# A change to a kernel

A Trainium2 kernel in Tile. Each change is traced through the code before it is run; then its result is given, and at the end why.

## The inputs

From the reference program:

~~~python
kernel_name = 'mk_cond_seq_d4_seqx_r8_4514a8'
~~~

The reference program's inputs, by name, type and shape:

~~~text
x: float32 [32, 128, 144]
cond_1152: float32 [32, 144]
L0_cond_w_mod: float32 [144, 864]
L0_cond_b_mod: float32 [864]
L0_cond_w_qkv: float32 [144, 432]
L0_cond_b_qkv: float32 [432]
L0_cond_g_q: float32 [9]
L0_cond_g_k: float32 [9]
L0_cond_w_proj: float32 [144, 144]
L0_cond_b_proj: float32 [144]
L0_cond_w1: float32 [144, 576]
L0_cond_b1: float32 [576]
L0_cond_w2: float32 [576, 144]
L0_cond_b2: float32 [144]
L1_cond_P: float32 [144, 64]
L1_cond_W: float32 [2016, 144]
L1_cond_b: float32 [2016]
L2_cond_W_qkv: float32 [144, 432]
L2_cond_b_qkv: float32 [432]
L2_cond_W_proj: float32 [144, 144]
L2_cond_b_proj: float32 [144]
L2_cond_W_fc1: float32 [144, 576]
L2_cond_b_fc1: float32 [576]
L2_cond_W_fc2: float32 [576, 144]
L2_cond_b_fc2: float32 [144]
L2_cond_W_ada: float32 [144, 864]
L2_cond_b_ada: float32 [864]
L3_cond_w_adaln: float32 [144, 864]
L3_cond_b_adaln: float32 [864]
L3_cond_w_qkv: float32 [144, 432]
L3_cond_b_qkv: float32 [432]
L3_cond_w_proj: float32 [144, 144]
L3_cond_b_proj: float32 [144]
L3_cond_w_gate: float32 [144, 4]
L3_cond_w1: float32 [4, 144, 576]
L3_cond_b1: float32 [4, 576]
L3_cond_w2: float32 [4, 576, 144]
L3_cond_b2: float32 [4, 144]
~~~

## The kernel

This version passes the check below. Parts that the changes do not touch are left out, as marked.

~~~python
from collections import defaultdict
from contextlib import ExitStack
import concourse.bass as bass
import concourse.tile as tile
from concourse import mybir
from concourse._compat import with_exitstack
F32 = mybir.dt.float32
U32 = mybir.dt.uint32
I32 = mybir.dt.int32
AF = mybir.ActivationFunctionType
ALU = mybir.AluOpType
AX = mybir.AxisListType
PSUM = bass.MemoryType.PSUM
DRAM = bass.MemoryType.DRAM
B, T, C = 32, 128, 144
KH = C // 2
CM, CR = 128, 16
NH, HD = 16, 9
FF = 4 * C
NFC = 5
# ... lines 21 to 31 stand in the diff
NSQ = 18
NSQ1 = 4
KP = 80
NB2 = B // 2
SH_A, SH_M, SC_A, SC_M = range(4)
MODC = 4 * (CM + 32)
SLOT = 16
ONE = HD
RSQRT = 0x5F3759DF
TINY = 2.0**-60
MASKED = 2.0**90
ROWS = (0, 2, 1, 3)
K_ID, K_MASK, K_TRI, K_UNIT, K_SU, K_I2, K_SGN = 0, 128, 130, 194, 258, 402, 546
K_THR = K_SGN + D
K_WTS = K_THR + 2 * NSQ
K_ONES = K_WTS + 2 * NSQ
K_END = K_ONES + D
@with_exitstack
def tile_kernel(ctx: ExitStack, tc: tile.TileContext, a: dict, out: bass.AP):
    nc = tc.nc
    ctx.enter_context(tc.manual_schedule())
    const = ctx.enter_context(tc.tile_pool(name="const", bufs=1))
    small = ctx.enter_context(tc.tile_pool(name="small", bufs=4))
    work = ctx.enter_context(tc.tile_pool(name="work", bufs=2))
    dram = ctx.enter_context(tc.tile_pool(name="dram", bufs=1, space=DRAM))
    ps_o = ctx.enter_context(tc.tile_pool(name="ps_o", bufs=1, space=PSUM))
    ps_m = ctx.enter_context(tc.tile_pool(name="ps_m", bufs=7, space=PSUM))
    def bank(shape, name):
        n = 1
        for s in shape[1:]:
            n *= s
        t = ps_m.tile([128, 512], F32, tag="m", name=name)
        v = t[: shape[0], :n]
        if len(shape) == 3:
            v = v.rearrange("p (a b) -> p a b", b=shape[2])
        elif len(shape) == 4:
            v = v.rearrange("p (a b c) -> p a b c", b=shape[2], c=shape[3])
        return v
    cst = const.tile([128, K_END], F32, name="cst")
    ident = cst[:, K_ID : K_ID + 128]
    rmask = cst[:, K_MASK : K_MASK + 2]
    x_sb = const.tile([128, B, C], F32, name="x_sb")
    def load_x(g):
        nc.sync.dma_start(
            x_sb[:, g * G : (g + 1) * G, :],
            a["x"][g * G : (g + 1) * G].rearrange("b t c -> t b c"),
        )
    def load(pool, name, q=None):
        t = pool.tile(list(a[name].shape), F32, name=name)
        (q or nc.sync).dma_start(t, a[name])
# ... lines 82 to 87 stand in the diff
    pe = prep.enter_context(tc.tile_pool(name="prep_expm", bufs=1))
    pw34 = pe.tile([128, 2, NB2, D], F32, name="pow34")
    def mat(name, tag=None):
        tag = tag or name
        if tag in ("pow1", "pow2"):
            at0 = MLP_COLS + 1024 * (tag == "pow2")
            return mlps[:, at0 : at0 + 1024].rearrange("p (b d) -> p b d", d=D)
        if tag in ("pow3", "pow4"):
            return pw34[:, int(tag == "pow4")]
        if tag in ("hi", "even_lo"):
            at0 = 4 + 2 * (tag == "hi")
            t = hid[:, at0 : at0 + 2].rearrange("p a i t -> p (a i t)")
            return t.rearrange("p (b d) -> p b d", d=D)
        return pe.tile([128, NB2, D], F32, tag=tag, name=name)
    def load_wmod(l, tags):
        w = []
        for k, tag in enumerate(tags):
            t = mat(f"{l}_wmod{k}", tag).rearrange("p b d -> p (b d)")[:KP, : MODC + 2 * C]
            nc.sync.dma_start(t, a[f"{l}_wmod"][:, k, :])
            w.append(t)
        return w
    cond = pp.tile([B, C], F32, name="cond")
    at = pp.tile([128, C + D], F32, name="at")
    nc.sync.dma_start(cond, a["cond"])
    nc.scalar.dma_start(cst[:, :K_UNIT], a["consts"][:, :K_UNIT])
    nc.scalar.dma_start(at[:, C:], a["consts"][:, K_UNIT:K_SU])
    nc.gpsimd.memset(at[D:, :C], 0.0)
# ... lines 115 to 127 left out
    def views(t, n1, n2):
        p = Block()
        p.w1, p.w1R = t[:, : n1 * 128], t[:, n1 * 128 : n1 * 256]
        p.w2 = t[:, n1 * 256 : n1 * 256 + n2 * C].rearrange("p (m c) -> p m c", c=C)
        return p
# ... lines 133 to 155 left out
    half = const.tile([128, 1], F32, name="half")
    nc.vector.memset(half, 0.5)
    before = const.tile([128, E, E], F32, name="before")
# ... lines 159 to 163 left out
    def ring(shape, name, n, fill):
        bufs = []
# ... lines 166 to 170 left out
        def take():
# ... lines 172 to 174 left out
    def zeros(t):
        nc.gpsimd.memset(t, 0.0)
    def fill_v(t):
        nc.gpsimd.memset(t, 0.0)
        tv = t.rearrange("p (q r) s -> p q r s", r=2)
# ... lines 180 to 199 left out
    def rows4(i):
        return slice(32 * i, 32 * i + 32)
    gates = dram.tile([3, 2, B * C], F32, name="gates")
    modM, modR = [], []
    def modulations(n):
# ... lines 205 to 207 left out
        ps = bank([128, 8, B], f"ps_mod{n}")
        for c in range(8):
            at0 = (c % 4) * (CM + 32)
            for r in range(1 if c < 4 else 4):
                m, at1 = (CM, at0) if c < 4 else (32, at0 + CM)
                for k in range(2):
                    rows = slice(0, KH + k)
# ... lines 215 to 224 left out
    def layer_gates(n):
        w = w_mods[n]
        psg = bank([B, 2, C], f"ps_gate{n}")
        for c in range(2):
            for k in range(2):
                rows = slice(0, KH + k)
# ... lines 231 to 240 left out
    def load_gates(layer, g, n):
        t = work.tile([128, G, C], F32, tag=f"gates{n}", name=f"gates_{layer}_{g}_{n}")
        nc.sync.dma_start(
            t.rearrange("p b c -> p (b c)"),
            gates[layer, n, g * G * C : (g + 1) * G * C].partition_broadcast(128),
        )
        return t
# ... lines 248 to 252 left out
    def prep_qr():
        ala = pq.tile([128, D], F32, name="ala")
        tri = cst[:, K_TRI : K_TRI + D]
        for j in range(D):
# ... lines 257 to 262 left out
            row = small.tile([128, C + 1], F32, tag="qrr", name=f"qrr{j}", bufs=2)
            s = small.tile([128, 8], F32, tag="qr", name=f"qr{j}")
            d, n2, nrm, den, rec = (s[:, i : i + 1] for i in range(5))
# ... lines 266 to 301 left out
        ps = bank([D, D], "ps_yr")
# ... lines 303 to 306 left out
        ps = bank([128, C + 1], "ps_uT")
        for h in range(2):
            rows = slice(h * D, (h + 1) * D)
# ... lines 310 to 319 left out
        ps = bank([128, 2, D], "ps_u")
# ... lines 321 to 324 left out
    def prep_expm():
# ... lines 326 to 335 left out
        for t in range(2):
            ps = bank([128, 512], f"ps_a{t}")
            for k in range(2):
                rows = slice(0, KH + k)
# ... lines 340 to 367 left out
        nc.vector.tensor_reduce(rs_, am, AX.X, ALU.add, apply_absolute_value=True)
        yield
        ps = bank([NB2, 2, D], "ps_norm")
# ... lines 371 to 398 left out
        ps = bank([128, NB2, NSQ + 1], "ps_vals")
        ones = cst[:NB2, K_ONES : K_ONES + D]
# ... lines 401 to 404 left out
        more = pe.tile([1, 1], mybir.dt.int32, name="more")
# ... lines 406 to 510 left out
    st = defaultdict(dict)
    gr = defaultdict(dict)
    def of(s):
        layer, b = divmod(s, B)
        return layer, b, (layer, b // G), b % G
# ... lines 516 to 520 left out
            bs = small.tile([128, 6], F32, tag="st", name=f"st_{kind}_{s}")
# ... lines 522 to 540 left out
        layer, b, g, i = of(s)
# ... lines 542 to 546 left out
        sh, sc = (SH_A, SC_A) if kind == "a" else (SH_M, SC_M)
        ps = bank([128, 2, T], f"ps_hT_{kind}_{s}")
# ... lines 549 to 561 left out
    def by_token(g, kind, i0, n, w, wR, name, rest_first=False):
# ... lines 563 to 572 left out
        ps = bank([128, n, w.shape[1]], f"{name}_{i0}")
# ... lines 574 to 615 left out
    def qk0_project(s):
        layer, b, g, i = of(s)
        ps = by_token0(g, i, 1, L0.wqk, L0.wqkR, f"ps_qk_{g[1]}")[:, 0, :]
        raw = work.tile(QS, F32, tag="qkraw", name=f"qkraw_{s}")
        sq = work.tile(QS, F32, tag="qksq", name=f"qksq_{s}", bufs=1)
# ... lines 621 to 649 left out
    def qk0_T(s):
        layer, b, g, i = of(s)
# ... lines 652 to 654 left out
        ps = bank([128, 4, T], f"ps_qkT_{s}")
# ... lines 656 to 662 left out
    def values(g, i0, n, rest_first=False):
        p = PARAMS[g[0]]
        if g[0] == 0:
            ps = by_token0(g, i0, n, p.wv, p.wvR, f"ps_v_{g[1]}")
            pss, copy = [ps.rearrange("p b c -> p (b c)")], nc.scalar.copy
        else:
            pss = yield from by_token(g, "a", i0, n, p.wv, p.wvR, f"ps_v_{g[0]}_{g[1]}", rest_first)
            copy = nc.vector.tensor_copy
        pair = take_v()
# ... lines 672 to 674 left out
        for i, ps in enumerate(pss):
            v = pair[:, 2 * m * i : 2 * m * (i + 1), :].rearrange("p (q r) s -> p q (r s)", r=2)
            src = ps.rearrange("p (q r d) -> p q r d", r=2, d=HD)
# ... lines 678 to 682 left out
    def largest(s):
        layer, b, g, i = of(s)
# ... lines 685 to 690 left out
    def scores(s, w, n):
        mm = ([], [])
        if s is not None:
            layer, b, g, i = of(s)
# ... lines 695 to 699 left out
            for t in range(2):
                for e in range(2):
                    rows = rows4(2 * n + e)
                    o = ps[e].rearrange("p (r t k) -> p r t k", r=2, t=2)[:, :, t, :]
                    mm[0].append((o, qT[rows, t, cols], kT[rows, :, t, cols]))
        if w is not None:
            layer, b, g, i = of(w)
# ... lines 707 to 709 left out
            for k in range(4):
                for e in range(2):
                    rows = rows4(2 * (1 - n) + e)
                    mm[1].append((pw[e][:, k * T : (k + 1) * T], kT[rows, k, cols], q2[rows, k % 2, :]))
        order = []
# ... lines 715 to 718 left out
        if s is not None:
            nmv = st[s]["nm"].rearrange("p (q s) -> p q s", s=SLOT)
            for e, view in enumerate(ps):
                at0 = 4 * n + 2 * e
# ... lines 723 to 747 left out
        on = work.tile([128, 2, T], F32, tag="on", name=f"on_{s}")
        nc.scalar.copy(on, po)
        st[s]["on"] = on
    def sums(s):
        po = st[s]["ot"][:, : 2 * T].rearrange("p (t q) -> p t q", t=2)
        for t in range(2):
            nc.tensor.transpose(po[:, t, :], st[s]["on"][:, t, :], ident)
        den = po.rearrange("p t (s c) -> p t s c", c=SLOT)[:, :, :, ONE]
# ... lines 756 to 761 left out
        on = st[s].pop("on").rearrange("p t q -> p (t q)")
# ... lines 763 to 779 left out
        nc.vector.tensor_tensor(oT, st[s].pop("on"), po, ALU.mult)
        st[s]["oT"] = oT
    sums_later = []
    def residual(b, ps, gate, name, later=False):
        def add():
            nc.gpsimd.tensor_tensor(x_sb[:, b, :], x_sb[:, b, :], t, ALU.add)
# ... lines 786 to 791 left out
    def project_out(s):
        layer, b, g, i = of(s)
        oT, w = st[s].pop("oT"), PARAMS[layer].wproj
        ps = bank([128, C], f"ps_pj_{s}")
# ... lines 796 to 798 left out
    def fc1(g, p, name, m, to, rest_first):
        hM, hR = gr[g]["hM_m"], gr[g]["hR_m"]
        pss = [bank([128, G, T], f"ps_h_{name}_{m + i}") for i in range(len(to))]
        cols = [slice(128 * (m + i), 128 * (m + i) + 128) for i in range(len(to))]
        tiles = [rows4((m + i) % 3) for i in range(len(to))]
        yield from both(
            [(ps, p.w1[:, c], hM) for ps, c in zip(pss, cols)],
            [(ps, p.w1R[r, c], hR[r]) for ps, c, r in zip(pss, cols, tiles)],
            rest_first,
        )
        t = small.tile([128, 1], F32, tag="gelu", name=f"gelu_{name}_{m}", bufs=1)
        nc.scalar.activation(t, half, AF.Gelu_apprx_tanh)
        for ps, i in zip(pss, to):
            n = 64 if g[0] < 2 and i == SHARED else 128
            nc.scalar.activation(hid[:n, i], ps[:n], AF.Gelu_apprx_tanh)
    def fc2(g, w2, i, first, name):
        ps = bank([128, C], f"ps_f_{name}")
        for m in range(NFC):
            at0 = first + m if m < NFC - 1 else SHARED
# ... lines 818 to 823 left out
        ps = fc2(g, MLPS[g[0]].w2, i, 0, f"{g[0]}_{b}")
        residual(b, ps, gr[g]["gm"][:, i, :], f"m_{g[0]}_{b}")
    def rotate_T(n):
        xM = work.tile([128, G, T], F32, tag="xM", name=f"xM_{n}", bufs=1)
        xR = work.tile([128, G, T], F32, tag="xR", name=f"xR_{n}", bufs=1)
        ps = bank([128, G, T], f"ps_xT_{n}")
        for i in range(G):
            nc.tensor.transpose(ps[:, i, :], x_sb[:, n * G + i, :CM], ident)
        nc.scalar.copy(xM, ps)
        ps = bank([128, G, T], f"ps_xR_{n}")
        for i in range(G):
            xr = take_xr()
            nc.gpsimd.tensor_copy(xr[:, :CR], x_sb[:, n * G + i, CM:])
            nc.tensor.transpose(ps[:, i, :], xr, ident)
        nc.scalar.copy(xR, ps)
        gr["rot", n] = xM, xR
    def rotate_in(n):
        xM, xR = gr.pop(("rot", n))
        ps = bank([128, 2, T], f"ps_z_{n}")
        for u, x in ((uM, xM), (uR, xR)):
            for h in range(2):
                nc.tensor.matmul(
                    ps[h * D : (h + 1) * D], u, x[:, 2 * h : 2 * h + 2, :],
                    start=u is uM, stop=u is uR,
                )
        zT = work.tile([128, 8, T], F32, tag="pr", name=f"zT_{n}", bufs=4)[:, :2, :]
        nc.scalar.copy(zT, ps)
        gr["rot", n] = zT
    def rotate(n):
        zT = gr.pop(("rot", n))
        for i in (0, 2, 1, 3):
            b, rows = n * G + i, slice(i // 2 * D, i // 2 * D + D)
            ps = bank([128, C], f"ps_d_{b}")
            nc.tensor.matmul(
# ... lines 858 to 863 stand in the diff
        ps = bank([128, T], f"ps_g_{g[1]}")
        for w, h in ((L3.wgate, hM), (L3.wgateR, hR)):
            for i in range(G):
                nc.tensor.matmul(ps[rows4(i)], w, h[:, i, :], start=h is hM, stop=h is hR)
        lgT = late.tile([128, T], F32, tag="lgT", name=f"lgT_{g[1]}")
        nc.scalar.copy(lgT, ps)
        yield
        ps = bank([128, 128], f"ps_gT_{g[1]}")
        nc.tensor.transpose(ps, lgT, ident)
        nc.vector.tensor_copy(lg, ps.rearrange("p (i e) -> p i e", i=G)[:, :, :E])
    def expert_ranks(g):
# ... lines 875 to 881 stand in the diff
        eq = small.tile(sh4, F32, tag="eq", name=f"eq_{g[1]}", bufs=2)
        other = lg.unsqueeze(2).to_broadcast(sh4)
        own = lg.unsqueeze(3).to_broadcast(sh4)
        nc.vector.tensor_tensor(gt, other, own, ALU.is_gt)
        nc.vector.tensor_tensor(eq, other, own, ALU.is_equal)
# ... lines 887 to 960 stand in the diff
        PARAMS[1] = load_attn(late, "L2", q)
        load_mlp("L2", MLP_COLS)
# ... lines 963 to 983 stand in the diff
    def without_means():
        nc.vector.tensor_scalar(g2, gqk[:, 0:1], gqk[:, 1:2], None, ALU.mult)
        wm = pp.tile([128, 32], F32, name="wm")
        for w in (L0.wqk, L0.wqkR):
            wh = w.rearrange("p (s d) -> p s d", d=HD)
            nc.vector.tensor_reduce(wm, wh, AX.X, ALU.add)
            nc.vector.tensor_scalar(wm, wm, 1.0 / HD, None, ALU.mult)
            nc.vector.tensor_tensor(wh, wh, wm.unsqueeze(2).to_broadcast([128, 32, HD]), ALU.subtract)
    def first_gates():
        layer_gates(0)
        w_mods.append(load_wmod("L3", ("pow1", "pow2")))
    prep_last = None
    rot_T = []
    def prepare_qr(tick, gap):
        nonlocal prep_qr, prep_last, qr_rest
        if late is not None:
            return
        if qr_rest:
            if tick < 0:
                pieces = {"e": 1, "stats": 2}
            else:
                pieces = {"a": 1, "t": 2, "den": 1, "y1": 1, "y2": 1}
            for _ in range(pieces.get(gap, 0)):
                next(prep_qr)
                qr_rest -= 1
        elif prep_qr:
            if next(prep_qr, 0) == 0:
# ... lines 1011 to 1023 left out
    GAP = 3
    first = (0, B + GAP, 2 * B + GAP)
    at_tick = {first[l] + b: l * B + b for l in range(3) for b in range(B)}
    gaps = defaultdict(list)
    stats = defaultdict(list)
    def put(tick, gap, f, *args):
        gaps[tick, gap].append((f, args))
    def put2(tick, gap, to, f, *args):
        halves = []
        def first_half():
            halves.append(f(*args))
            next(halves[0])
        def second_half():
            for _ in halves[0]:
                pass
        put(tick, gap, first_half)
        put(tick, to, second_half)
    for layer in range(3):
        ahead = 5 if layer == 0 else 6
        for n in range(NG):
            g = (layer, n)
            t0 = first[layer] + n * G
# ... lines 1046 to 1076 left out
            if layer == 0:
                for i in (0, 2):
                    put(t0 + i // 2, "b", lambda g=g, i=i: list(values(g, i, 2)))
            elif layer == 1:
                put2(t0, "stats", "b", values, g, 0, 2, True)
                put2(t0 + 1, "stats", "b", values, g, 2, 2, True)
            else:
                put2(t0, "y2", "y2", values, g, 0, 2, True)
                put2(t0 + 1, "den", "pre1", values, g, 2, 2)
            if layer:
                put2(t0 - 2, "c", "c", qk_chunks, g)
                if g == (1, 0):
                    put(t0 - 2, "y2", qk_masked, g)
                for r in (1, 0):
                    if layer == 2 and n > 2:
                        for t in range(2):
                            put(t0 - 2 + (r == 0), "z", qk_mask, g, nc.gpsimd, t, r)
                    elif g != (1, 0):
                        put(t0 - 1, "a", qk_mask, g, nc.gpsimd, 0, r)
                        put(t0 - 1, "b0", qk_mask, g, nc.scalar, 1, r)
            if layer == 0:
                put2(t0 + 10, "stats", "b", mlp1, g, 0, (0, 1, 2), True)
                put2(t0 + 11, "d", "d", mlp1, g, 3, (3, SHARED), False)
                for i in range(G):
                    put(t0 + 12 + i // 2, "bd"[i % 2], mlp2, g, i)
            elif layer == 1:
                put2(t0 + 8, "c", "c", mlp1, g, 0, (0, 1, 2), True)
                put2(t0 + 9, "c", "c", mlp1, g, 3, (3, SHARED), True)
# ... lines 1105 to 1133 stand in the diff
            prepare_qr(tick, gap)
            prepare_expm(tick, gap)
        if gap == ("t" if tick < 0 else "e" if tick < first[1] else "stats") and tick in stats:
            ln_stats(stats.pop(tick))
        for f, args in gaps.pop((tick, gap), ()):
# ... lines 1139 to 1152 stand in the diff
        fill(tick, "e")
        fill(tick, "t")
        scores(s0, s1, 0)
        fill(tick, "stats")
        if s2 is not None:
            weigh(s2)
        fill(tick, "b0")
        fill(tick, "b")
        fill(tick, "den")
        joined = tick >= first[1]
        if s2 is not None and not joined:
            sums(s2)
        fill(tick, "pre1")
        if s2 is not None and joined:
            sums_by_blocks(s2)
        scores(s0, s1, 1)
        fill(tick, "c")
        if s2 is not None and not joined:
            divide_T(s2)
        fill(tick, "y1")
        if s2 is not None and not joined:
            divide(s2)
        fill(tick, "y2")
        fill(tick, "y3")
        if not joined:
            fill(tick, "d")
        if s0 is not None:
# ... lines 1180 to 1217 left out
def kernel(**inputs):
# ... lines 1219 to 1221 left out
    inputs = {k: np.asarray(v) for k, v in inputs.items()}
    arrays = {"x": inputs["x"], "cond": inputs["cond_1152"]}
# ... lines 1224 to 1233 left out
    def main_and_rest(name, w, b, n):
        arrays[name] = np.ascontiguousarray(w[:CM])
        rest = np.zeros((4, 32, w.shape[1]), w.dtype)
# ... lines 1237 to 1239 left out
    for name, (wqkv, bqkv, wproj, bproj) in _ATTN.items():
        w, b = inputs[wqkv], inputs[bqkv]
        src = (HD * h[:, None] + d).ravel()
        if name == "L0":
            to = (HD * (8 * ht + 2 * hj + hr)[:, None] + d).ravel()
            n = C
        else:
            to = ((128 * ht + 32 * hj + SLOT * hr)[:, None] + d).ravel()
            n = 256
        wqk, bqk = np.zeros((C, 2 * n), w.dtype), np.zeros(2 * n, w.dtype)
        for i in range(2):
            wqk[:, i * n + to] = w[:, i * C + src]
            bqk[i * n + to] = b[i * C + src]
        if name != "L0":
            bqk[n + 128 * ht + 32 * hj + SLOT * hr + ONE + ht] = 1.0
        main_and_rest(f"{name}_wqk", wqk, bqk, 1 if name == "L0" else 4)
        main_and_rest(f"{name}_wv", w[:, 2 * C :], b[2 * C :], 1 if name == "L0" else 4)
        wp = np.zeros((128, 2, C), w.dtype)
        wp[((32 * hj + SLOT * hr)[:, None] + d).ravel(), np.repeat(ht, HD)] = inputs[wproj][src]
        wp[ONE, 0] = inputs[bproj]
        arrays[f"{name}_wproj"] = wp
    def mlp(name, w1, b1, w2):
        rest = np.zeros((128, w1.shape[1]), w1.dtype)
        for m in range(w1.shape[1] // 128):
            k, cols = m % 3, slice(128 * m, 128 * m + 128)
            rest[32 * k : 32 * k + CR, cols] = w1[CM:, cols]
            rest[32 * k + CR, cols] = b1[cols]
        w2 = w2.reshape(-1, 128, C).transpose(1, 0, 2).reshape(128, -1)
        arrays[f"{name}_mlp"] = np.hstack([w1[:CM], rest, w2])
    for l, ks in (("L0", ("w1", "b1", "w2", "b2")), ("L2", ("W_fc1", "b_fc1", "W_fc2", "b_fc2"))):
        w1, b1, w2, b2 = (inputs[f"{l}_cond_{k}"] for k in ks)
# ... lines 1271 to 1286 stand in the diff
    for name, (wn, bn) in _MOD.items():
        w, b = inputs[wn], inputs[bn]
        wm, bm = np.zeros((C, MODC + 2 * C), w.dtype), np.zeros(MODC + 2 * C, w.dtype)
        for i, chunk in enumerate((0, 3, 1, 4)):
            to, src = i * (CM + 32), slice(chunk * C, (chunk + 1) * C)
            wm[:, to : to + C], bm[to : to + C] = w[:, src], b[src]
            if i < 2:
                bm[to + C] = 1.0
            else:
                bm[to + C : to + CM + 32] = -1.0
        for i, chunk in enumerate((2, 5)):
            to, src = MODC + i * C, slice(chunk * C, (chunk + 1) * C)
            wm[:, to : to + C], bm[to : to + C] = w[:, src], b[src]
        arrays[f"{name}_wmod"] = halves(wm, bm)
    g = np.zeros((128, 2), inputs["L0_cond_g_q"].dtype)
    for i, k in enumerate(("L0_cond_g_q", "L0_cond_g_k")):
        g.reshape(8, SLOT, 2)[:, :HD, i] = inputs[k]
    arrays["g"] = g
    W, bias = inputs["L1_cond_W"], inputs["L1_cond_b"]
    iu, ju = np.triu_indices(D, k=1)
    w4 = np.zeros((KP, 2, D, D), W.dtype)
    cols = W.T.reshape(2, KH, -1).transpose(1, 0, 2)
    for i, j in ((iu, ju), (ju, iu)):
        w4[:KH, :, i, j] = cols
        w4[KH, 1, i, j] = bias
    arrays["W4"] = w4
# ... lines 1313 to 1323 left out
~~~

## The check

Each version is built for the chip and then run in the instruction-level simulator with its race detector on. The run must end, and the outputs must be finite and agree with the reference within bounds. A version can fail by a data race, a semaphore race, a deadlock, NaN or inf, wrong values, a read of memory that it has not written, or a refusal by the build. The simulator fills memory that was never written with NaN and refuses most reads of bytes that still belong to an earlier tile. Tile gives a tile its slot at its first write; tiles of one tag take their slots in the order in which the code first writes them, while other ready work may be reordered; a deadlock over slots is found when the kernel is built.

## Change 1, to the kernel above

~~~diff
--- before.py
+++ after.py
@@ -21,11 +21,13 @@
 SHARED = 8
 NPC = 9
 MLP_COLS = NFC * (128 + 128 + C)
-PAIR_COLS = NPC * (256 + C)
 D = 64
 E = 4
 G = 4
 NG = B // G
+SETS = ((0,), (1,), (2, 3), (4, 5), (6, 7))
+EXP2_COLS = 4 * C
+DUMP = 4096
 EPS = 1e-6
 SCALE = HD**-0.5
 THETA = 2.0
@@ -82,6 +84,7 @@
         return t
     mlps = const.tile([128, MLP_COLS + 2048], F32, name="mlps")
     hid = const.tile([128, NPC, G, T], F32, name="hid")
+    hid_flat = hid.rearrange("p m i t -> p (m i t)")
     prep = ExitStack()
     pp = prep.enter_context(tc.tile_pool(name="prep", bufs=1))
     pq = prep.enter_context(tc.tile_pool(name="prep_qr", bufs=1))
@@ -858,6 +861,40 @@
                 ps, zT[rows, i % 2, :], rotU[rows, 2 * n + i % 2, :], start=True, stop=True
             )
             nc.vector.tensor_tensor(x_sb[:, b, :], x_sb[:, b, :], ps, ALU.add)
+    set_of = {n: (k, i) for k, ns in enumerate(SETS) for i, n in enumerate(ns)}
+    class Experts:
+        pass
+    sets = []
+    row_bufs = [hid_flat[:, 2304 + 256 * i : 2560 + 256 * i] for i in range(3)]
+    xg_bufs = [hid_flat[:, 3072 + 256 * i : 3328 + 256 * i] for i in range(6)]
+    h_bufs = [hid_flat[:, 1152 * i : 1152 * i + 1152] for i in range(2)]
+    def expert_constants():
+        K = Experts()
+        t = load(late, "sorting", nc.sync)
+        K.iota, K.lower, K.slot = t[:, :128], t[:, 128:256], t[:, 256:275]
+        K.row = t[:, 275:291].rearrange("p (b k) -> p b k", k=2)
+        K.cw = late.tile([128, G, 32], F32, name="cw_rows")
+        nc.gpsimd.memset(K.cw, 0.0)
+        for k, ns in enumerate(SETS):
+            S = Experts()
+            S.nb = G * len(ns)
+            S.nt = 2 * S.nb + 3
+            S.x = dram.tile([S.nb * T, 256], F32, name=f"expert_x{k}")
+            S.y = dram.tile([DUMP + 2048, C], F32, name=f"expert_y{k}")
+            gen = places(k)
+            S.steps = lambda gen=gen: next(gen, None)
+            sets.append(S)
+        return K
+    def token_rows(s):
+        layer, b, g, i = of(s)
+        k, j = set_of[g[1]]
+        ps = bank([128, 2, 128], f"ps_row_{s}")
+        nc.tensor.transpose(ps[:, 0, :], gr[g]["hM_m"][:, i, :], ident)
+        nc.tensor.transpose(ps[:, 1, :], gr[g]["hR_m"][:, i, :], ident)
+        row = row_bufs[b % 3]
+        nc.vector.tensor_copy(row, ps.rearrange("p a c -> p (a c)"))
+        at0 = (j * G + i) * T
+        nc.sync.dma_start(sets[k].x[at0 : at0 + T], row)
     def gate_logits(g):
         gr[g]["lg"] = lg = small.tile([128, G, E], F32, tag="lg", name=f"lg_{g[1]}", bufs=2)
         hM, hR = gr[g]["hM_m"], gr[g]["hR_m"]
@@ -875,7 +912,14 @@
         lg = gr[g]["lg"]
         sh = [128, G, E]
         sh4 = [128, G, E, E]
-        cw = small.tile(sh, F32, tag="cw", name=f"cw_{g[1]}", bufs=2)
+        k, j = set_of[g[1]]
+        S, at0 = sets[k], j * G
+        if j == 0:
+            S.sel = small.tile([128, 9, E], F32, tag="sel", name=f"sel_{k}", bufs=2)
+            S.one = small.tile([128, 8, 2, E], F32, tag="one_k", name=f"one_k_{k}", bufs=2)
+            S.w = small.tile([128, 8, 2], F32, tag="w_k", name=f"w_k_{k}", bufs=3)
+            nc.vector.memset(S.sel[:, S.nb], 0.0)
+        cw = small.tile([128, G, E], F32, tag="cw", name=f"cw_{g[1]}", bufs=6)
         rank = small.tile(sh, F32, tag="rank", name=f"rank_{g[1]}", bufs=2)
         one = small.tile([128, G, 1], F32, tag="one", name=f"one_{g[1]}", bufs=2)
         gt = small.tile(sh4, F32, tag="gt", name=f"gt_{g[1]}", bufs=2)
@@ -887,74 +931,284 @@
         nc.vector.tensor_tensor(eq, eq, before.unsqueeze(1).to_broadcast(sh4), ALU.mult)
         nc.vector.tensor_tensor(gt, gt, eq, ALU.add)
         nc.vector.tensor_reduce(rank, gt, AX.X, ALU.add)
-        nc.vector.tensor_scalar(rank, rank, 1.5, None, ALU.is_lt)
+        nc.vector.tensor_tensor(
+            S.one[:, at0 : at0 + G], rank.unsqueeze(2).to_broadcast([128, G, 2, E]),
+            K.iota[:, :2].unsqueeze(1).unsqueeze(3).to_broadcast([128, G, 2, E]), ALU.is_equal,
+        )
+        rank = S.sel[:, at0 : at0 + G]
+        nc.vector.tensor_tensor(
+            rank, S.one[:, at0 : at0 + G, 0], S.one[:, at0 : at0 + G, 1], ALU.add
+        )
         nc.vector.tensor_reduce(one, lg, AX.X, ALU.max)
         nc.vector.tensor_tensor(lg, lg, one.to_broadcast(sh), ALU.subtract)
         gr[g]["cw"] = cw, rank, one
     def expert_weights(g):
         lg, (cw, rank, one) = gr[g].pop("lg"), gr[g]["cw"]
+        k, j = set_of[g[1]]
+        S, at0 = sets[k], j * G
         nc.scalar.activation(lg, lg, AF.Exp)
-        nc.vector.tensor_tensor(cw, lg, rank, ALU.mult)
-        nc.vector.tensor_reduce(one, cw, AX.X, ALU.add)
+        nc.vector.tensor_tensor(lg, lg, rank, ALU.mult)
+        nc.vector.tensor_reduce(one, lg, AX.X, ALU.add)
         nc.vector.reciprocal(one, one)
-        nc.vector.tensor_tensor(cw, cw, one.to_broadcast([128, G, E]), ALU.mult)
+        nc.vector.tensor_tensor(
+            cw, lg, one.to_broadcast([128, G, E]), ALU.mult
+        )
+        of_k = small.tile([128, G, 2, E], F32, tag="of_k", name=f"of_k_{g[1]}", bufs=1)
+        nc.vector.tensor_tensor(
+            of_k, S.one[:, at0 : at0 + G],
+            cw.unsqueeze(2).to_broadcast([128, G, 2, E]), ALU.mult,
+        )
+        nc.vector.tensor_reduce(S.w[:, at0 : at0 + G], of_k, AX.X, ALU.add)
         gr[g]["cw"] = cw
-    def moe_bias(g, i):
-        if i == 0:
-            gr[g]["acc"] = late.tile([128, G, C], F32, tag="acc", name=f"acc_{g[1]}", bufs=2)
-        acc = gr[g]["acc"][:, i, :]
-        for e in range(E):
-            w = gr[g]["cw"][:, i, e : e + 1]
-            t = acc
-            if e:
-                t = late.tile([128, C], F32, tag="bias", name=f"bias_{g[1]}_{i}_{e}", bufs=2)
-            nc.gpsimd.tensor_scalar(t, L3.b2[:, e, :], w, 0.0, ALU.mult, ALU.add)
-            if e:
-                nc.gpsimd.tensor_tensor(acc, acc, t, ALU.add)
-    def moe1(g, pair, part, rest_first):
-        to = ((0, 1, 2), (SHARED, 3, 4), (5, 6, 7))[part]
-        return fc1(g, PAIRS[pair], f"3_{g[1]}_{pair}", 3 * part, to, rest_first)
-    def shared_by_gate(g, pair):
-        cwx = late.tile([128, G, 2, 64], F32, tag="cwx", name=f"cwx_{g[1]}_{pair}", bufs=1)
-        cw = gr[g]["cw"][:, :, 2 * pair : 2 * pair + 2]
-        nc.gpsimd.tensor_copy(cwx, cw.unsqueeze(3).to_broadcast([128, G, 2, 64]))
+    def places(k):
+        S = sets[k]
+        nb, nt = S.nb, S.nt
+        ps = bank([128, 9, E], f"ps_pre_{k}")
+        nc.tensor.matmul(ps[:, : nb + 1], K.lower, S.sel[:, : nb + 1], start=True, stop=False)
+        ones = cst[:, K_ONES : K_ONES + 1].to_broadcast([128, 128])
+        for b in range(nb):
+            nc.tensor.matmul(
+                ps[:, b + 1 : nb + 1], ones,
+                S.sel[:, b : b + 1].to_broadcast([128, nb - b, E]), start=False, stop=b == nb - 1,
+            )
+        tb = small.tile([128, 3, E], F32, tag="tb", name=f"tb_{k}", bufs=1)
+        ni = small.tile([128, E], I32, tag="ni", name=f"ni_{k}", bufs=1)
+        ge = small.tile([128, E, E], F32, tag="ge", name=f"ge_{k}", bufs=1)
+        nc.vector.tensor_scalar(ni, ps[:, nb], 127.0, None, ALU.add)
+        nc.vector.tensor_scalar(ni, ni, 7, None, ALU.logical_shift_right)
+        nc.vector.tensor_copy(tb[:, 0], ni)
+        nc.vector.tensor_tensor(
+            ge, before, tb[:, 0].unsqueeze(1).to_broadcast([128, E, E]), ALU.mult
+        )
+        nc.vector.tensor_reduce(tb[:, 1], ge, AX.X, ALU.add)
+        pos = small.tile([128, 8, E], F32, tag="pos", name=f"pos_{k}", bufs=1)[:, :nb]
+        nc.vector.scalar_tensor_tensor(
+            pos, tb[:, 1].unsqueeze(1).to_broadcast([128, nb, E]), 128.0, ps[:, :nb],
+            ALU.mult, ALU.add,
+        )
+        at_k = small.tile([128, 8, 2, E], F32, tag="at_k", name=f"at_k_{k}", bufs=1)[:, :nb]
+        nc.vector.tensor_tensor(
+            at_k, S.one[:, :nb], pos.unsqueeze(2).to_broadcast([128, nb, 2, E]), ALU.mult
+        )
+        pk = small.tile([128, 16], F32, tag="pk", name=f"pk_{k}", bufs=1)[:, : 2 * nb]
+        nc.vector.tensor_reduce(pk, at_k.rearrange("p b k e -> p (b k) e"), AX.X, ALU.add)
+        pi = small.tile([128, 3, 16], I32, tag="pi", name=f"pi_{k}", bufs=1)[:, :, : 2 * nb]
+        nc.vector.tensor_copy(pi[:, 2], pk)
+        nc.vector.tensor_scalar(pi[:, 0], pi[:, 2], 7, None, ALU.logical_shift_right)
+        nc.vector.tensor_scalar(pi[:, 1], pi[:, 2], 127, None, ALU.bitwise_and)
+        hilo = small.tile([128, 2, 16], F32, tag="hilo", name=f"hilo_{k}", bufs=1)[:, :, : 2 * nb]
+        nc.vector.tensor_copy(hilo, pi[:, :2])
         yield
-        ps = bank([128, G, T], f"ps_cw_{g[1]}_{pair}")
-        for i in range(G):
-            nc.tensor.transpose(ps[:, i, :], cwx[:, i, :, :].rearrange("p e c -> p (e c)"), ident)
-        nc.vector.tensor_tensor(hid[:, SHARED], hid[:, SHARED], ps, ALU.mult)
-    def moe2(g, e, i):
-        for _ in moe2_parts(g, e, i):
-            pass
-    def moe2_parts(g, e, i):
-        acc, w2, at0 = gr[g]["acc"][:, i, :], PAIRS[e // 2].w2, 4 * (e % 2)
-        ps = bank([128, 2, C], f"ps_f_3_{g[1]}_{e}_{i}")
-        for m in range(4):
+        tv = work.tile([128, 16, 19], F32, tag="qksq", name=f"tv_{k}", bufs=1)[:, : 2 * nb, :nt]
+        sh = [128, 2 * nb, nt]
+        nc.vector.tensor_tensor(
+            tv, K.iota[:, :nt].unsqueeze(1).to_broadcast(sh),
+            hilo[:, 0].unsqueeze(2).to_broadcast(sh), ALU.is_equal,
+        )
+        nc.vector.tensor_tensor(
+            tv, tv, K.row[:, :nb].rearrange("p b k -> p (b k)").unsqueeze(2).to_broadcast(sh),
+            ALU.mult,
+        )
+        late_than = small.tile([1, 19, E - 1], F32, tag="lt", name=f"lt_{k}", bufs=1)[:, :nt]
+        nc.vector.tensor_tensor(
+            late_than, K.iota[:1, :nt].unsqueeze(2).to_broadcast([1, nt, E - 1]),
+            tb[:1, 1, 1:].unsqueeze(1).to_broadcast([1, nt, E - 1]), ALU.is_ge,
+        )
+        ex = small.tile([1, 19], F32, tag="ex", name=f"ex_{k}", bufs=1)[:, :nt]
+        nc.vector.tensor_reduce(ex, late_than, AX.X, ALU.add)
+        S.expert = small.tile([1, 19], I32, tag="expert", name=f"expert_{k}", bufs=2)
+        nc.vector.tensor_copy(S.expert[:, :nt], ex)
+        yield
+        ids = small.tile([128, 19], F32, tag="ids", name=f"ids_{k}", bufs=1)[:, :nt]
+        for q in range(nb // 2):
+            hot = work.tile([128, 4, 128], F32, tag=("xM", "xR")[q % 2], name=f"hot_{k}_{q}", bufs=1)
+            ps = bank([128, 19], f"ps_slots_{k}_{q}")[:, :nt]
+            for i in range(4):
+                at0 = 4 * q + i
+                nc.vector.tensor_scalar(
+                    hot[:, i], K.iota, hilo[:, 1, at0 : at0 + 1], None, ALU.is_equal
+                )
+            for i in range(4):
+                nc.tensor.matmul(ps, hot[:, i], tv[:, 4 * q + i], start=i == 0, stop=i == 3)
+            if q == 0:
+                nc.vector.tensor_copy(ids, ps)
+            else:
+                nc.vector.tensor_tensor(ids, ids, ps, ALU.add)
+            yield
+        S.take = small.tile([128, 19], I32, tag="take", name=f"take_{k}", bufs=2)
+        S.give = small.tile([128, 19], I32, tag="give", name=f"give_{k}", bufs=2)
+        empty = small.tile([128, 19], F32, tag="empty", name=f"empty_{k}", bufs=1)
+        nc.vector.scalar_tensor_tensor(
+            empty[:, :nt], ids, DUMP - 0.5, K.slot[:, :nt], ALU.is_lt, ALU.mult
+        )
+        nc.vector.tensor_copy(S.take[:, :nt], ids)
+        nc.vector.tensor_tensor(S.give[:, :nt], ids, empty[:, :nt], ALU.add)
+        nc.vector.tensor_scalar(S.take[:, :nt], S.take[:, :nt], 1023, None, ALU.bitwise_and)
+        yield
+    def tiles_of(k, j):
+        return range(2 * j, min(2 * j + 2, sets[k].nt))
+    n_taken = {"x": 0, "h": 0, "w": 0}
+    def fetch(k, t):
+        S = sets[k]
+        S.xg = getattr(S, "xg", {})
+        S.xg[t] = xg_bufs[n_taken["x"] % 6]
+        n_taken["x"] += 1
+        nc.gpsimd.indirect_dma_start(
+            S.xg[t], None, S.x[:, :],
+            bass.IndirectOffsetOnAxis(ap=S.take[:, t : t + 1].bitcast(U32), axis=0),
+        )
+    def fetch_w(k, j):
+        S = sets[k]
+        S.w1 = getattr(S, "w1", {})
+        n = n_taken["w"]
+        n_taken["w"] += 1
+        slot = mlps[:, 3 * FF * (n % 2) : 3 * FF * (n % 2 + 1)]
+        half_ = mlps[:, 6 * FF + C * (n % 3) : 6 * FF + C * (n % 3 + 1)]
+        S.w1[j] = slot, half_
+        for u, t in enumerate(tiles_of(k, j)):
+            e = nc.values_load(
+                S.expert[:, t : t + 1], engines=(mybir.EngineType.SP,), min_val=0, max_val=E - 1
+            )
+            rows = slice(64 * u, 64 * u + 64)
+            nc.sync.dma_start(
+                slot[:, FF * u : FF * u + FF], a["L3_w1"][bass.ds(e * 128, 128), :]
+            )
+            nc.sync.dma_start(
+                slot[rows4(u), 2 * FF : 3 * FF], a["L3_w1R"][bass.ds(e * 32, 32), :]
+            )
+            nc.sync.dma_start(half_[rows], a["L3_w2h"][bass.ds(e * 64, 64), :])
+    def turned(k, j):
+        S = sets[k]
+        n = len(tiles_of(k, j))
+        ps = bank([128, 4, 128], f"ps_X_{k}_{j}")
+        for u, t in enumerate(tiles_of(k, j)):
+            x = S.xg.pop(t)
+            nc.tensor.transpose(ps[:, 2 * u], x[:, :128], ident)
+            nc.tensor.transpose(ps[:, 2 * u + 1], x[:, 128:], ident)
+        S.xT = late.tile([128, 4, 128], F32, tag="xT", name=f"xT_{k}_{j}", bufs=1)
+        nc.scalar.copy(S.xT[:, : 2 * n], ps[:, : 2 * n])
+    def expert1(k, j):
+        S, xT = sets[k], sets[k].xT
+        ts = list(enumerate(tiles_of(k, j)))
+        slot, half_ = S.w1.pop(j)
+        psa = [bank([128, 4, 128], f"ps_H_{k}_{t}") for u, t in ts]
+        psc = bank([128, 128], f"ps_Hc_{k}_{j}")
+        for u, t in ts:
+            for m in range(4):
+                at0 = FF * u + 128 * m
+                nc.tensor.matmul(
+                    psa[u][:, m], slot[:, at0 : at0 + 128], xT[:, 2 * u], start=m == 0, stop=False
+                )
+        for u, t in ts:
+            at0 = FF * u + 512
             nc.tensor.matmul(
-                ps[:, 0, :], hid[:, at0 + m, i, :], w2[:, at0 + m, :], start=m == 0, stop=m == 3
-            )
-        yield
-        if e % 2 == 0:
-            nc.tensor.matmul(
-                ps[:, 1, :], hid[:, SHARED, i, :], w2[:, SHARED, :], start=True, stop=True
-            )
-        w = gr[g]["cw"][:, i, e : e + 1]
-        nc.vector.scalar_tensor_tensor(acc, ps[:, 0, :], w, acc, ALU.mult, ALU.add)
-        if e % 2 == 0:
-            nc.vector.tensor_tensor(acc, acc, ps[:, 1, :], ALU.add)
-    def moe_out(g):
-        acc, n = gr[g]["acc"], g[1]
-        xg = x_sb[:, n * G : (n + 1) * G, :]
-        nc.gpsimd.tensor_tensor(acc, acc, gr[g]["gm"], ALU.mult)
-        nc.gpsimd.tensor_tensor(xg, xg, acc, ALU.add)
-        nc.sync.dma_start(out[n * G : (n + 1) * G].rearrange("b t c -> t b c"), xg)
+                psc[64 * u : 64 * u + 64], slot[:, at0 : at0 + 64], xT[:, 2 * u],
+                start=True, stop=False,
+            )
+        for m in range(5):
+            at0 = 2 * FF + 128 * m
+            for u, t in ts:
+                rows = rows4(u)
+                o, n = (psa[u][:, m], 128) if m < 4 else (psc[64 * u : 64 * u + 64], 64)
+                nc.tensor.matmul(
+                    o, slot[rows, at0 : at0 + n], xT[rows, 2 * u + 1], start=False, stop=m >= 3
+                )
+        t = small.tile([128, 1], F32, tag="gelu", name=f"gelu_3_{k}_{j}", bufs=1)
+        nc.scalar.activation(t, half, AF.Gelu_apprx_tanh)
+        H = S.H = h_bufs[n_taken["h"] % 2]
+        n_taken["h"] += 1
+        for u, t in ts:
+            nc.scalar.activation(
+                H[:, 512 * u : 512 * u + 512], psa[u].rearrange("p m t -> p (m t)"),
+                AF.Gelu_apprx_tanh,
+            )
+        n = 64 * len(ts)
+        nc.scalar.activation(H[:n, 1024:1152], psc[:n], AF.Gelu_apprx_tanh)
+        S.job = k, j, half_, H, ts
+    def expert2(job):
+        k, j, half_, H, ts = job
+        S = sets[k]
+        at = [
+            nc.values_load(
+                S.expert[:, t : t + 1], engines=(mybir.EngineType.PE,), min_val=0,
+                max_val=E - 1,
+            ) * EXP2_COLS
+            for u, t in ts
+        ]
+        ps = [bank([128, C], f"ps_Y_{k}_{t}") for u, t in ts]
+        def w(at0, u):
+            return exp_w2[:, at0 : at0 + (E - 1) * EXP2_COLS + C][:, bass.ds(at[u], C)]
+        for u, t in ts:
+            for m in range(4):
+                at0 = 512 * u + 128 * m
+                nc.tensor.matmul(
+                    ps[u], H[:, at0 : at0 + 128], w(C * m, u), start=m == 0, stop=False
+                )
+        for u, t in ts:
+            rows = slice(64 * u, 64 * u + 64)
+            nc.tensor.matmul(ps[u], H[rows, 1024:1152], half_[rows], start=False, stop=True)
+        y = late.tile([128, 2, C], F32, tag="ys", name=f"ys_{k}_{j}", bufs=3)
+        for u, t in ts:
+            nc.vector.tensor_copy(y[:, u], ps[u])
+        for u, t in ts:
+            to_give.append((k, t, y, u))
+    to_give = []
+    def give():
+        if not to_give:
+            return
+        k, t, y, u = to_give.pop(0)
+        S = sets[k]
+        nc.gpsimd.indirect_dma_start(
+            S.y[:, :], bass.IndirectOffsetOnAxis(ap=S.give[:, t : t + 1].bitcast(U32), axis=0),
+            y[:, u], None,
+        )
+    def fetch_y(s):
+        layer, b, g, i = of(s)
+        k, j = set_of[g[1]]
+        at0 = DUMP + (j * G + i) * T
+        y = work.tile([128, 2, C], F32, tag="qkraw", name=f"y_{s}")
+        nc.sync.dma_start(
+            y, sets[k].y[at0 : at0 + 2048].rearrange("(q t) c -> t q c", t=T)[:, 0:16:8]
+            if False else sets[k].y[DUMP : DUMP + 2048].rearrange("(q t) c -> t q c", t=T)[
+                :, j * G + i : j * G + i + 9 : 8
+            ],
+        )
+        st[s]["y"] = y
+    def gate_bias(g):
+        cw = K.cw
+        nc.gpsimd.tensor_copy(cw[:, :, :E], gr[g].pop("cw"))
+        ps = bank([128, 128], f"ps_cwT_{g[1]}")
+        nc.tensor.transpose(ps, cw.rearrange("p i e -> p (i e)"), ident)
+        t = late.tile([128, 128], F32, tag="cwT", name=f"cwT_{g[1]}")
+        nc.scalar.copy(t, ps)
+        gr[g]["cwT"] = t
+    def combine(g, i0):
+        cwT, n = gr[g]["cwT"], g[1]
+        k, j = set_of[n]
+        S = sets[k]
+        ps = [bank([128, C], f"ps_b2_{n}_{i0 + i}") for i in range(2)]
+        for i in range(2):
+            rows = slice(32 * (i0 + i), 32 * (i0 + i) + E)
+            nc.tensor.matmul(ps[i], cwT[rows], b2[rows], start=True, stop=True)
+        for i in range(2):
+            s = 2 * B + n * G + i0 + i
+            b, at0 = n * G + i0 + i, j * G + i0 + i
+            y = st[s].pop("y")
+            acc = y[:, 0]
+            nc.vector.scalar_tensor_tensor(
+                acc, acc, S.w[:, at0, 0:1], ps[i], ALU.mult, ALU.add
+            )
+            nc.vector.scalar_tensor_tensor(
+                acc, y[:, 1], S.w[:, at0, 1:2], acc, ALU.mult, ALU.add
+            )
+            nc.gpsimd.tensor_tensor(acc, acc, gr[g]["gm"][:, i0 + i, :], ALU.mult)
+            nc.gpsimd.tensor_tensor(x_sb[:, b, :], x_sb[:, b, :], acc, ALU.add)
+        b = n * G + i0
+        nc.sync.dma_start(out[b : b + 2].rearrange("b t c -> t b c"), x_sb[:, b : b + 2, :])
     late = L3 = None
-    PAIRS = []
-    def load_pair(n, t):
-        nc.sync.dma_start(t, a[f"L3_{n}_mlp"])
-        PAIRS.append(views(t, NPC, NPC))
+    exp_w2 = K = b2 = None
     def load_late():
-        nonlocal late, L3
+        nonlocal late, L3, exp_w2, K, b2
         prep.close()
         late = ctx.enter_context(tc.tile_pool(name="late", bufs=1))
         q = nc.sync
@@ -963,21 +1217,22 @@
         PARAMS[2] = L3 = Block()
         for k in ("wgate", "wgateR"):
             setattr(L3, k, load(late, f"L3_{k}", q))
-        load_pair(0, late.tile([128, PAIR_COLS], F32, name="pair0"))
+        exp_w2 = late.tile([128, E * EXP2_COLS], F32, name="exp_w2")
+        q.dma_start(exp_w2, a["L3_w2"])
+        b2 = late.tile([128, C], F32, name="b2")
+        q.dma_start(b2, a["L3_b2"])
+        K = expert_constants()
     def load_L3():
         t, at0 = rotU.rearrange("p b c -> p (b c)"), 0
-        for k in ("wqk", "wqkR", "wv", "wvR", "wproj", "b2"):
+        for k in ("wqk", "wqkR", "wv", "wvR", "wproj"):
             src = a[f"L3_{k}"]
-            shape = [128, E, C] if k == "b2" else list(src.shape)
+            shape = list(src.shape)
             n = shape[1] * (shape[2] if len(shape) == 3 else 1)
             v = t[:, at0 : at0 + n]
             at0 += n
-            if k == "b2":
-                nc.sync.dma_start(v, src.partition_broadcast(128))
             if len(shape) == 3:
                 v = v.rearrange("p (m c) -> p m c", c=shape[2])
-            if k != "b2":
-                nc.sync.dma_start(v, src)
+            nc.sync.dma_start(v, src)
             setattr(L3, k, v)
     prep_qr, prep_expm = prep_qr(), prep_expm()
     g2 = const.tile([128, 1], F32, name="g2")
@@ -1105,29 +1360,99 @@
                 for i in range(G):
                     put(t0 + (10, 10, 11, 11)[i], "bdbc"[i], mlp2, g, i)
             else:
+                for i in range(G):
+                    put(t0 + i + 4, "den", token_rows, 2 * B + n * G + i)
                 put2(t0 + 7, "den", "c", gate_logits, g)
                 put(t0 + 8, "e", expert_ranks, g)
                 put(t0 + 8, "stats", expert_weights, g)
-                for i in range(G):
-                    put(t0 + 8 + i // 2, "cdab"[i], moe_bias, g, i)
-                for pair in range(2):
-                    at_ = t0 + 8 + 2 * pair
-                    put2(at_, "stats", "b0", moe1, g, pair, 0, True)
-                    put2(at_, "den", "pre1", moe1, g, pair, 1, False)
-                    put2(at_ + 1, "stats", "b0", moe1, g, pair, 2, True)
-                    put2(at_, "stats", "y1", shared_by_gate, g, pair)
-                    put2(at_, "y2", "y3", moe2_parts, g, 2 * pair, 0)
-                    put(at_ + 1, "b", moe2, g, 2 * pair, 1)
-                    put(at_ + 1, "c", moe2, g, 2 * pair, 2)
-                    put(at_ + 1, "y2", moe2, g, 2 * pair, 3)
-                    for i in range(G):
-                        put(at_ + 2, "aabb"[i], moe2, g, 2 * pair + 1, i)
-                put(t0 + 12, "b", moe_out, g)
+    units = []
+    for k, ns in enumerate(SETS):
+        ready = first[2] + G * ns[-1] + 8
+        end = first[2] + G * SETS[k + 1][-1] + 10 if k + 1 < len(SETS) else None
+        nt = 2 * G * len(ns) + 3
+        pairs = (nt + 1) // 2
+        units.append((ready, end, nt, pairs))
     put(-5, "b", modulations, 0)
     put(-4, "b", first_gates)
     put(-4, "z", without_means)
     put(first[1] + B - 10, "c", load_L3)
-    put(first[1] + B + 7, "d", lambda: load_pair(1, mlps[:, :PAIR_COLS]))
+    SLOTS = ("b0", "pre1", "y2")
+    need_gm = defaultdict(list)
+    def slot_of(q):
+        return q // len(SLOTS), SLOTS[q % len(SLOTS)]
+    def put_sets():
+        pairs_ = [(k, j) for k, u in enumerate(units) for j in range(u[3])]
+        order, when = [], {}
+        for J, (k, j) in enumerate(pairs_):
+            order += [("f", J)] + [("s", J - 1)] * (j > 0)
+            if j == units[k][3] - 1:
+                order.append(("s", J))
+        q = 0
+        for k, (ready, end, nt, pairs) in enumerate(units):
+            for gap in ("b0", "pre1") + ("c", "y2") * (G * len(SETS[k]) // 4) + ("z",):
+                put(ready, gap, lambda k=k: sets[k].steps())
+            mine = [u for u in order if pairs_[u[1]][0] == k]
+            q0 = max(q, len(SLOTS) * (ready + 2))
+            room = None if end is None else len(SLOTS) * end - q0
+            for i, u in enumerate(mine):
+                q = when[u] = q0 + (i if room is None else i * room // len(mine))
+            q += 1
+        for a, b in zip(order, order[1:]):
+            assert when[a] <= when[b], (a, b, when[a], when[b])
+        def fetches(J, q):
+            k, j = pairs_[J]
+            q = max(q, len(SLOTS) * (units[k][0] + 1) + 1)
+            assert q < when["f", J], (J, q, when["f", J])
+            for t in range(2 * j, min(2 * j + 2, units[k][2])):
+                put(*slot_of(q), fetch, k, t)
+        def fetches_w(J, q):
+            k, j = pairs_[J]
+            q = max(q, len(SLOTS) * (units[k][0] + 1) + 1)
+            assert q < when["f", J], (J, q, when["f", J])
+            put(*slot_of(q), fetch_w, k, j)
+        jobs = {}
+        def first_product(J):
+            expert1(*pairs_[J])
+            jobs[J] = sets[pairs_[J][0]].job
+        for J in range(3):
+            fetches(J, 0)
+        for J in range(2):
+            fetches_w(J, 0)
+        seen, next_w = set(), 2
+        for u in order:
+            J, at_ = u[1], when[u]
+            k, j = pairs_[J]
+            if u[0] == "f":
+                if J == 0:
+                    put(*slot_of(at_ - 1), turned, k, j)
+                put(*slot_of(at_), first_product, J)
+                if J + 1 < len(pairs_):
+                    put(*slot_of(max(at_, when["f", J + 1] - 1)), turned, *pairs_[J + 1])
+            else:
+                put(*slot_of(at_), lambda J=J: expert2(jobs.pop(J)))
+                for i in range(1, 3):
+                    put(*slot_of(at_ + i), give)
+                if J + 3 < len(pairs_):
+                    fetches(J + 3, at_)
+                if j == units[k][3] - 1:
+                    done = at_ // len(SLOTS) + 2
+                    for i, nn in enumerate(SETS[k]):
+                        g = 2, nn
+                        put(done + i, "den", gate_bias, g)
+                        for i0 in (0, 2):
+                            for ii in range(2):
+                                put(done + i, ("b", "y1")[i0 // 2], fetch_y, 2 * B + nn * G + i0 + ii)
+                            put(done + i, ("c", "z")[i0 // 2], combine, g, i0)
+                        need_gm[done + i - 1].append(nn)
+            seen.add(u)
+            while (
+                next_w < len(pairs_) and ("f", next_w - 2) in seen
+                and (next_w < 3 or ("s", next_w - 3) in seen)
+            ):
+                fetches_w(next_w, at_)
+                next_w += 1
+        return done + 2
+    last_tick = put_sets()
     def fill(tick, gap):
         prepare_qr(tick, gap)
         while (tick, gap) == (last_prep, "b0") and late is None:
@@ -1139,14 +1464,16 @@
             f(*args)
         prepare_expm(tick, gap)
     last_prep = first[1] - 5
-    for tick in range(-6, first[2] + B + 14):
+    for tick in range(-6, last_tick):
         s0, s1, s2 = (at_tick.get(tick - k) for k in range(3))
         for layer in range(3):
             for n in range(NG):
                 if tick == first[layer] + n * G:
                     gr[layer, n]["ga"] = load_gates(layer, n, 0)
-                if tick == first[layer] + n * G + (6 if layer else 9):
+                if layer < 2 and tick == first[layer] + n * G + (6 if layer else 9):
                     gr[layer, n]["gm"] = load_gates(layer, n, 1)
+        for n in need_gm.get(tick, ()):
+            gr[2, n]["gm"] = load_gates(2, n, 1)
         while sums_later:
             sums_later.pop()()
         fill(tick, "a")
@@ -1271,16 +1598,22 @@
         pad = np.zeros((C + 1, 64), w1.dtype)
         w2 = np.vstack([w2, b2, pad[:63, :1].repeat(C, 1)])
         mlp(l, np.hstack([w1, pad[:C]]), np.hstack([b1, pad[C]]), w2)
-    for n in range(2):
-        w1, b1, w2 = ([inputs[f"L3_cond_{k}"][2 * n + i] for i in range(2)] for k in ("w1", "b1", "w2"))
-        w1, b1 = (
-            np.concatenate([x[0][..., :384], x[0][..., 512:], x[1][..., 512:], x[0][..., 384:512],
-                            x[1][..., :512]], axis=-1)
-            for x in (w1, b1)
-        )
-        w2 = np.vstack([w2[0][:512], w2[1][:512], w2[0][512:], w2[1][512:]])
-        mlp(f"L3_{n}", w1, b1, w2)
-    arrays["L3_b2"] = inputs["L3_cond_b2"].ravel()
+    w1, b1, w2, bias = (inputs[f"L3_cond_{k}"] for k in ("w1", "b1", "w2", "b2"))
+    rest = np.zeros((E, 32, FF), w1.dtype)
+    rest[:, :CR], rest[:, CR] = w1[:, CM:], b1
+    arrays["L3_w1"] = w1[:, :CM].reshape(E * 128, FF)
+    arrays["L3_w1R"] = rest.reshape(E * 32, FF)
+    arrays["L3_w2"] = w2[:, :512].reshape(E, 4, 128, C).transpose(2, 0, 1, 3).reshape(128, -1)
+    arrays["L3_w2h"] = w2[:, 512:].reshape(E * 64, C)
+    b2 = np.zeros((128, C), w1.dtype)
+    for e in range(E):
+        b2[e::32] = bias[e]
+    arrays["L3_b2"] = b2
+    p = np.arange(128)
+    arrays["sorting"] = np.hstack([
+        np.tile(p, (128, 1)), p[:, None] < p, p[:, None] + 128 * p[:19],
+        (DUMP + p[:, None, None] + 128 * p[:8, None] + 1024 * p[:2]).reshape(128, -1),
+    ]).astype(w1.dtype)
     w = inputs["L3_cond_w_gate"]
     w = np.pad(w, ((0, 0), (0, 32 - E)))
     main_and_rest("L3_wgate", w, np.zeros(32, w.dtype), 1)
~~~

### Trace

1. Inventory, hunk by hunk.
 - Constants: `PAIR_COLS` goes; `SETS`, `EXP2_COLS`=576 and `DUMP`=4096 arrive.
 - `hid_flat`: a view of hid, 9·4·128 = 4608 columns.
 - New functions: `expert_constants`, `token_rows`, `places`, `tiles_of`, `fetch`, `fetch_w`, `turned`, `expert1`, `expert2`, `give`, `fetch_y`, `gate_bias`, `combine`. They touch, among others, hid, mlps, DRAM `expert_x/y`, and tags sel, one_k, w_k, cw, qksq, xM/xR, qkraw, xT, ys, cwT.
 - `load_late`/`load_L3`: pair0 is dropped; exp_w2, b2 and sorting are added; b2 leaves rotU.
 - Schedule: `units`, `put_sets`, `need_gm`, new last tick.
 - Host: arrays repacked per expert.

2. hid aliasing. `h_bufs` cover 0..2304, `row_bufs` 2304..3072, `xg_bufs` 3072..4608, so the three are disjoint and end exactly at 4608. Does layer 1 still use hid? Its last `mlp2` is at t0+11 = 63+11 = 74 and it uses slots 0–3 and 8. Rows begin at tick 71 but sit in slots 4.5–6. The first `fetch` is at q = 3·76+1 = 229, tick 76, after slot 8 is free.

3. mlps. FF=576: two slots of 1728 end at 3456, three halves of 144 end at 3888, and the width is 4048. L2's weights at 2000..4000 are last read at tick 74, and the first `fetch_w` is at tick 76.

4. Schedule by hand. first[2]=67. Ready ticks are 75, 79, 87, 95, 103; pairs are 6, 6, 10, 10, 10. Set 0: q0=231, room 12, 12 units: f0 231, f1 232, s0 233, f2 234, …, s5 242. Set 1: 243..265 by twos. Set 2: 267..289. Set 3: 291..313. Set 4: 315..334. The monotone assert holds. Fetch asserts: J=0..2 at 229, below 231, 232 and 234; J=6 at max(239,241)=241 <243; J=12 at 265 <267; J=22 at 289 <291; J=32 at 313 <315. Last done = 334//3+2 = 113, so combines fall at 113 and 114 and `range(-6, 115)` reaches them. Gap "z" must run with s0 None, which the passing code already relies on at tick -4 (`without_means`).

5. Do the rotating buffers get overwritten early? `fetch(J+3)` is queued at s_J, after `turned(J)`, which is at or before f_J; six xg buffers hold three pairs. mlps slot n%2: `fetch_w(J+2)` is put after f_J, in the same gap but later in the list (J=2 at 231 behind f0). Half n%3: J=3 is put at 233 behind s0. Each order is textual, and Tile adds the waits.

6. Steps of `places`: two yields, nb/2 yields, one final: 5 for nb=4, 7 for nb=8. Puts: 2 + 2·len + 1 = 5 and 7. So `S.take` exists by "z" of ready, one tick before the fetch.

7. Slots by tag, as a deadlock question. cw has 6: group 6 writes at 99 and group 0 leaves at 82; group 7 at 103, group 1 at 90. w_k has 3: set 3 at 91, set 0 done at 82; set 4 at 99, set 1 done at 90. expert, take and give have 2: set 2 at 87, set 0's last use near 81; set 4 at 103, set 2's near 97. sel and one_k: set 2 at 83, set 0 read at 75; set 4 at 99, set 2 at 87. gates1 has 2: loads at 81, 89, 97, 98, 105, 106, 112, 113, each consumed the next tick. qkraw: two y tiles per combine, fetched in "b" and "y1", eaten in "c" and "z". ys has 3; two gives follow each job and the last job has one tile. None blocks.

8. hot shares tags xM/xR with bufs=1. Could `rotate_T` hold one? rotU is overwritten by `load_L3` at tick 57, so every rotation has finished before tick 75.

9. Sorting arithmetic. sorting width is 128+128+19+16 = 291. `lower` is r<c, an exclusive prefix; ones-matmuls add the earlier blocks; column nb gives totals, with `S.sel[:, S.nb]` zeroed. Tile count is at most 2nb+3 for four experts. ids = 4096+p+128b+1024k are exact in fp32. `& 1023` leaves the token row, below nb·128. Empty slots give row 0 for take and a distinct p+128t ≤ 2431 for give, below DUMP. Indices within one scatter are unique, as the Trainium skill requires of indirect scatters. `ones` takes K_ONES on all 128 rows; the constant's rows are built in left-out lines, so its lower rows cannot be read here.

10. Experts. `psa`: start at m=0 clears the bank's bits, m=1..3 overwrite clear bits, and the rest then accumulates. The Trainium skill says a first_mm clears the whole bank on the quadrants written, which this uses. `psc`: u=0 and u=1 start on separate quadrant pairs, so neither clears the other. Two row tiles (0 and 32) write psc at m=4: same bank, different quadrants. The skill measures the collision per bank × quadrant but also quotes a guide against different row tiles in one bank; old `gate_logits` does not settle it, having full K. This stays a small risk.

11. A lone last tile: psc[:64], H[:64], xT[:, :2] and ps[:, :2] are written and read alike, so no unwritten half is read. Dynamic weight window: 432+1728+144 = 2304, the exact width of exp_w2; the expert index is at most 3. w2h has 64 rows per expert, w2's rows 512..576.

12. Combine. b2 rows are 32i+e, and cwT rows 32i..+4 come from the transposed `K.cw`, zeroed outside E. fetch_y takes blocks a and a+8, a ≤ 7, slice end 16 of 16. Every such row is given before it is fetched: the last gives are at 335 and 336, the fetch at tick 113. acc reads one PSUM operand. gm and x_sb follow the old formula.

13. `token_rows` at t0+i+4 "den": token 3 lands at t0+7 "den", the very gap where `gate_logits` already needed all four; earlier tokens follow one tick apart. The lines writing hM_m are left out, so per-token timing rests on that spacing.

14. Space. late: about +17.5 KB against −22.2 KB (pair0 14400, acc 4608, bias, cwx). small: about +3.5 KB, also present during prep; the prep total cannot be formed from the print.

15. Weighing. No certain fault was found. Residual risks are the prep-phase space, K_ONES' lower rows, and register-addressed operands the builder might refuse. The riskiest new access is the gather/scatter through DRAM; `S.give` and `S.take` bounds close it. A pass is forecast.

Verdict before the run: it passes the check (chance of passing: 71 in 100).

### Result

The version passed the check. It also gave the right result on a Trainium2 chip.

## Why change 1 passed

A near version failed with a data race:

~~~text
PsumBankConflict: PSUM bank conflict (core 0): PE WRITE(ps_b2_0_0_15907) and the earlier PE WRITE(ps_b2_0_0_15907) both use PSUM bank 5, partitions 0-31, and nothing orders them: the earlier instruction is PE instruction #5992 and engine PE is only synchronized with PE instructions through #5977. PSUM collision: two Tensor Engine matmuls from different row tiles (stationary operands at SBUF partitions 0 and 32, tiling mode 32x128) write the same PSUM bank quadrant (partitions 0-127 and 0-127) without ordering. The PE array runs different row tiles of one tiling mode concurrently; on trn2 this is NRT error 1004 (PSUM_COLLISION) at 4 or more fp32 columns per matmul and silently wrong sums at 1 [cut]
~~~

From that version to this one:

~~~diff
--- before.py
+++ after.py
@@ -1187,8 +1187,8 @@
         k, j = set_of[n]
         S = sets[k]
-        ps = bank([128, 2, C], f"ps_b2_{n}_{i0}")
+        ps = [bank([128, C], f"ps_b2_{n}_{i0 + i}") for i in range(2)]
         for i in range(2):
             rows = slice(32 * (i0 + i), 32 * (i0 + i) + E)
-            nc.tensor.matmul(ps[:, i], cwT[rows], b2[rows], start=True, stop=True)
+            nc.tensor.matmul(ps[i], cwT[rows], b2[rows], start=True, stop=True)
         for i in range(2):
             s = 2 * B + n * G + i0 + i
@@ -1197,5 +1197,5 @@
             acc = y[:, 0]
             nc.vector.scalar_tensor_tensor(
-                acc, acc, S.w[:, at0, 0:1], ps[:, i], ALU.mult, ALU.add
+                acc, acc, S.w[:, at0, 0:1], ps[i], ALU.mult, ALU.add
             )
             nc.vector.scalar_tensor_tensor(
@@ -1406,4 +1406,8 @@
             for t in range(2 * j, min(2 * j + 2, units[k][2])):
                 put(*slot_of(q), fetch, k, t)
+        def fetches_w(J, q):
+            k, j = pairs_[J]
+            q = max(q, len(SLOTS) * (units[k][0] + 1) + 1)
+            assert q < when["f", J], (J, q, when["f", J])
             put(*slot_of(q), fetch_w, k, j)
         jobs = {}
@@ -1413,5 +1417,8 @@
         for J in range(3):
             fetches(J, 0)
-        for n, u in enumerate(order):
+        for J in range(2):
+            fetches_w(J, 0)
+        seen, next_w = set(), 2
+        for u in order:
             J, at_ = u[1], when[u]
             k, j = pairs_[J]
@@ -1438,4 +1445,11 @@
                             put(done + i, ("c", "z")[i0 // 2], combine, g, i0)
                         need_gm[done + i - 1].append(nn)
+            seen.add(u)
+            while (
+                next_w < len(pairs_) and ("f", next_w - 2) in seen
+                and (next_w < 3 or ("s", next_w - 3) in seen)
+            ):
+                fetches_w(next_w, at_)
+                next_w += 1
         return done + 2
     last_tick = put_sets()
~~~

The easiest place to break is `combine`. Its two matmuls take `cwT[rows]` with `rows = slice(32 * (i0 + i), 32 * (i0 + i) + E)`, so for `i0` = 0 the stationary operands start at partitions 0 and 32. These are two row tiles, and each writes all 128 output partitions.

The near version gave both matmuls one tile, `bank([128, 2, C], f"ps_b2_{n}_{i0}")`, written through `ps[:, i]`. Disjoint columns did not help. The message names PE writes to `ps_b2_0_0`, bank 5, stationary operands at partitions 0 and 32, tiling mode 32x128, with nothing ordering them.

The deciding rule is in the message and in the Trainium skill's PSUM page: different row tiles of one tiling mode may not write one bank quadrant together, and TensorE queue order does not prevent it. The Tile notes add that two live tiles never share a bank.

The line `ps = [bank([128, C], f"ps_b2_{n}_{i0 + i}") for i in range(2)]` gives each row tile its own bank, and `ps[i]` carries that into the vector reads. The same diff also moves `fetch_w`, which the message does not report: the near version queued the weights of pair 2 at 229, into the slot that f0 reads at 231, and step 5 checks the new order.

The other small-K pairs are separated too: `psa[u]` and `ps[u]` by bank, and the two `psc` halves by quadrant.

The trace in hindsight. The forecast was right, but its reasons miss the main risk. Step 12 checks rows, fetches and operand count in `combine`, not the two row tiles that collided in the near version. Step 15 names the DRAM gather and scatter as riskiest instead.

One sentence of step 5 is too wide: `fetch_w(J+2)` shares the gap of f_J only for the first pair of a set. Elsewhere it also waits for s_(J-1) and lands in a later gap (J=3 at 233, f1 at 232), so its conclusion stands. Recounted: units 231 to 334, done 113, hid 4608 columns, mlps 3888 of 4048, weight window 2304.

Step 10 raised the right kind of hazard, for `psc`, and left it open. The halves sit in different quadrants, and the simulator pass and the correct chip result support that.

The result also settles the doubts over prep space, the lower K_ONES rows and the register-addressed operands. Steps 9, 13 and 14 rested partly on lines or totals not printed.

To carry over. When a change adds matmuls of one tiling mode whose stationary operands start at different 32-partition offsets, check that their outputs never share a PSUM bank quadrant without ordering; disjoint columns of one bank are not enough.
